# A change to a kernel

A Trainium2 kernel in raw Bass. Each change is traced through the code before it is run; then its result is given, and at the end why.

## The inputs

From the reference program:

~~~python
kernel_name = 'mk_flamingo_gated_d2_seqx_r4_36c070'
~~~

The reference program's inputs, by name, type and shape:

~~~text
x: float32 [8, 256, 512]
ctx_2048: float32 [8, 256, 512]
g_xattn: float32 [2]
g_ffn: float32 [2]
L0_ffn_w_gate_up: float32 [4096, 512]
L0_ffn_w_proj: float32 [512, 2048]
L1_xattn_q_w: float32 [512, 512]
L1_xattn_q_b: float32 [512]
L1_xattn_k_w: float32 [512, 512]
L1_xattn_k_b: float32 [512]
L1_xattn_v_w: float32 [512, 512]
L1_xattn_v_b: float32 [512]
L1_xattn_k_img_w: float32 [512, 512]
L1_xattn_k_img_b: float32 [512]
L1_xattn_v_img_w: float32 [512, 512]
L1_xattn_v_img_b: float32 [512]
L1_xattn_o_w: float32 [512, 512]
L1_xattn_o_b: float32 [512]
L1_xattn_norm_q_w: float32 [512]
L1_xattn_norm_k_w: float32 [512]
L1_xattn_norm_k_img_w: float32 [512]
L1_ffn_w_norm: float32 [512]
L1_ffn_w_gv: float32 [4096, 512]
L1_ffn_w_out: float32 [512, 2048]
~~~

## The kernel

This version passes the check below. Parts that the changes do not touch are left out, as marked.

~~~python
from collections import namedtuple
from contextlib import ExitStack
import concourse.bass as bass
from concourse import mybir
ALU = mybir.AluOpType
ACT = mybir.ActivationFunctionType
F32 = mybir.dt.float32
BF16 = mybir.dt.bfloat16
F16 = mybir.dt.float16
U16T = mybir.dt.uint16
AX_X = mybir.AxisListType.X
P = 128
D = 512
KD = D // P
HID = 2048
KH = HID // P
NB = 8
S = 256
TB = S // P
NT = NB * TB
NH = 16
DH = D // NH
HH = NH // 2
NG = NH // 4
HV = DH + 1
TRI = S + P
SCALE = float(DH) ** -0.5
W_COLS = KD * 2 * HID + KH * D
UP_AT = KD * 2 * HID
W_STEP = W_COLS // NB
UNIT = W_STEP // 3
LN_EPS = 1e-5
MAGIC = 1.5 * 2.0 ** 23
NEG = -1e30
Sems = namedtuple("Sems", """
    ld_cst ld_gc ld_x0 ld_x1 ld_kt0 ld_kt1 ld_rv0 ld_rv1 ld_w00 ld_w01 ld_w02 ld_w1a ld_w1b ld_wk ld_wk2 ld_wv ld_sel ld_wqo ld_kb ld_row ld_wn
ld_k0 ld_k1 ld_v0 ld_v1 st_kv0 st_kv1 st_out0 st_out1
    own pool_own const gate m_in m_tot m_scl
    a_ve a_rstd a_xn a_xt a_xtr a_sc a_scr a_mhl a_mt a_mtr a_st a_ex a_pv a_pvr a_sum a_sumr a_ot a_otr a_xo
# ... lines 40 to 46 stand in the diff
class Own:
    def __init__(self, sem):
        self.sem, self.n = sem, 0
    def up(self):
        self.n += 1
        return self.sem, 1
    def now(self):
        return self.sem, self.n
class Ring:
    def __init__(self, banks, order):
        self.banks, self.order = banks, order
        assert len(order) % len(banks) == 0
        self.index = {o[0]: k for k, o in enumerate(order) if o}
    def bank(self, name):
        return self.banks[self.index[name] % len(self.banks)]
    def freed(self, name, turn):
        k = self.index[name]
        while True:
            k -= len(self.banks)
            if k < 0:
                k += len(self.order)
                turn -= 1
            if self.order[k]:
                _, sem, n, j, late = self.order[k]
                if turn - late in range(NB):
                    return sem, n * (turn - late) + j + 1
                if turn < -1:
                    return sem, 0
class Places:
    def __init__(self, raised):
        self.raised, self.at, self.last = raised, {}, {}
    def put(self, bank, name, batch):
        sem, n, j, _ = self.raised[name]
        self.at[name, batch] = (bank,) + self.last[bank]
        self.last[bank] = (sem, n * batch + j + 1)
    def turn(self, turn, orders):
        for bank, names in zip((4, 5, 6, 7), orders):
            for name in names.split():
                batch = turn - self.raised[name][3]
                if batch in range(NB) and (name, batch) not in self.at:
                    self.put(bank, name, batch)
# ... lines 88 to 109 left out
def corners(bank):
    return bank[:, 0:2 * S].rearrange("p (a b) -> p a b", a=2)[:, :, 0:P]
def strip(bank, m):
    return corners(bank)[:, :, m * DH:(m + 1) * DH]
def build(nc, x, ctx, ctxT, gates, w0, w1, wkv, wqo, vec, wnorm, wqk, cols, cst, masks, selq, selc, out):
    with ExitStack() as stack:
# ... lines 116 to 121 left out
        KEEP = [("identf", (P,), F32), ("identb", (P,), BF16), ("ones", (DH,), F32), ("gate", (4,), F32), ("tgate", (4,), F32),
                ("minus_half", (4,), F32), ("abs_sum", (24,), F32), ("scl", (24,), F32), ("wscale", (4,), F32), ("mv", (2, 2), F32),
                ("stats", (2, 6), F32), ("ve", (2,), F32), ("rstd", (2,), F32), ("mean", (2,), F32), ("ss", (3, 8), F32),
                ("sm", (3, 4), F32), ("selc", (4, P), BF16), ("trip", (P,), BF16), ("row", (D,), F32), ("qbias", (D,), BF16), ("cols", (12,), F32),
                ("nqk", (4,), F32), ("mvd", (2, 2), F32), ("statsd", (2, 6), F32), ("rstdd", (2,), F32), ("ri", (2,), F32), ("slope", (2,), F32),
                ("shift", (2,), F32), ("smd", (4, 2), F32), ("sv", (2, 2), F32), ("warm", (2,), F32), ("wmax", (16,), F32), ("hs", (4,), F32), ("yv", (2,), F32), ("yi", (2,), F32), ("um", (2, 4), F32), ("so", (2, 2), F32)]
        keep, kept = views(ARENA, KEEP)
        rest = ARENA[:, (kept + 31) // 32 * 8:]
        def area(a, plan):
            v, used = views(a, plan)
            assert used <= a.free_size() * 4, (used, a.free_size() * 4, plan)
            return v
        bufA = area(rest, [("wkv", (2, KD * D), F32), ("xn", (TB, D), F32), ("QT", (2 * KD, S), F32), ("KT", (2 * KD, S), F32),
                           ("RV", (2 * TB, D), F32), ("PT", (8, TRI), F32), ("OT", (KD, S), F32), ("tmp", (TB, D), F32), ("kv", (2, D), F32),
                           ("block", (P,), BF16), ("maskS", (4, P), BF16), ("maskT", (4, P), BF16), ("selq", (2, P), BF16), ("count", (2, DH), F32),
                           ("NM", (TB, NH), F32), ("MHL", (2 * TB, P), BF16), ("MTA", (2, S), BF16), ("rec", (TB, NH), F32)])
        w1f = W1[:, :].bitcast(F32)
        scrA = area(w1f, [("raw0", (3, UNIT), F32), ("raw1", (2, UNIT), F32), ("a", (4, UNIT), BF16), ("sg", (4, UNIT), BF16),
                          ("s", (3, UNIT), BF16), ("t", (UNIT,), BF16), ("m", (UNIT,), BF16),
                          ("SS", (2, S), F32)])
        pre = area(W0[:, :].bitcast(F32), [("cst", (2 * P,), F32), ("masks", (8 * P,), F32), ("selq", (2 * P,), F32), ("selc", (4 * P,), F32)])
        below, CT = rest[:, 0:rest.free_size() - KD * S], rest[:, rest.free_size() - KD * S:].rearrange("p (k s) -> p k s", k=KD)
        bufB = area(below, [("wqo", (2, KD * D), F32), ("xn", (TB, D), F32), ("XT", (4, KD * S), F16), ("SG", (2, D), F32), ("h", (3, D), F32),
                            ("HX", (6, D), F16), ("acc", (2, D), F32), ("sq", (2, D), F32), ("raw", (2, 1024), F32), ("pos", (1024,), BF16),
                            ("neg", (1024,), BF16), ("row", (D,), F32), ("left", (D,), F32)])
# ... lines 147 to 153 stand in the diff
        vbs = bufB["left"].rearrange("p (k c) -> p k c", k=KD)
        bufC = area(below, [("wqo", (2, KD * D), F32), ("F", (TB, D), F32), ("xn", (TB, D), F32), ("PT", (8, 2 * S), F32), ("OT", (KD, S), F32),
                            ("UT", (KH * P,), BF16), ("U16", (HID,), BF16), ("q16", (TB, D), BF16), ("QQ", (TB, D), BF16), ("SG", (2, D), F32),
                            ("h", (TB, D), F32), ("K0", (TB, D), F32), ("sq", (D,), BF16), ("NM", (TB, NH), F32)])
        bufC.update(area(bufC["K0"].rearrange("p a b -> p (a b)"), [("wn", (D,), F32), ("rec", (S,), F32), ("MT", (S,), BF16),
                                                                          ("MHL", (TB, P), BF16)]))
        bufC.update({n + "16": v for n, v in area(below, [("wqo", (2, KD * D), F32), ("F", (TB, 2 * D), U16T), ("xn", (TB, 2 * D), U16T)]).items()})
        CT16 = CT.rearrange("p k s -> p (k s)").bitcast(U16T).rearrange("p (k s) -> p k s", k=KD)
        diag = scrA["raw0"][:, 0, 0:P]
        bank = stack.enter_context(nc.psum_tensor("bank", [P, 8, 512], F32))
        banks = [bank[:, n, :] for n in range(8)]
        kv_store = nc.dram_tensor("kv_store", (NB, 2, TB, P, D), F32, kind="Internal").ap()
        s = Sems(*[stack.enter_context(nc.semaphore("s_" + name)) for name in Sems._fields])
        late = 1
        by_bank = (2, 3, 0, 1)
        def scores_of(first):
            return [(f"sc{g}", s.a_scr, 4, g, late) for g in (first, first + 1)]
        def probs_of(j, first):
            return [(f"pr{g}", s.a_ex, 16, 4 * g + by_bank.index(j), late) for g in (first, first + 1)]
        kv = [[(f"kv{i}", s.a_kvr, 4, i, late * (i // 2))] for i in range(4)]
        gs = [("gs0", s.a_s, 3, 0, 0), ("gs1", s.a_s, 3, 1, late), ("gs2", s.a_s, 3, 2, late)]
        ringA = [Ring([banks[0]], scores_of(0) + [("mt0", s.a_mtr, 2, 0, late)] + scores_of(2) + [("mt1", s.a_mtr, 2, 1, late)]),
                 Ring([banks[1]], scores_of(0) + [("ot2", s.a_otr, 3, 0, 2)] + kv[0] + scores_of(2) + kv[1]),
                 Ring([banks[2]], scores_of(0) + gs[1:3] + scores_of(2) + gs[0:1]),
                 Ring([banks[3]], scores_of(0) + gs[1:3] + scores_of(2) + gs[0:1]),
# ... lines 179 to 186 left out
        raised = {"mt": (s.c_mtr, 1, 0, 1)}
        for j in range(8):
            raised[f"g{j}"], raised[f"v{j}"] = (s.d_sg, 8, j, 3), (s.d_u, 8, j, 3)
        for g in range(NG):
            raised[f"w{g}"] = (s.c_pvr, 4, g, 1)
        for k in range(2):
            for name, sem, lag in (("kt", s.c_ktr, 0), ("pq", s.c_qn, 0), ("xt", s.c_xtr, -1), ("po", s.c_xo, 2), ("y", s.d_res, 3)):
                raised[f"{name}{k}"] = (sem, 2, k, lag)
            raised[f"tq{k}"] = (s.c_qtr, 4, 2 * k + 1, 0)
        raised["ua"], raised["uv"], raised["z"] = (s.d_lasta, 0, 0, 3), (s.d_lastv, 0, 0, 3), (s.d_res, 2, 1, 3)
        raised["bs"], raised["vb"] = (s.b_me, 1, 0, 0), (s.c_vor, 1, 0, 0)
        places = Places(raised)
        places.last = {4: (s.a_pvr, 2 * NB), 5: (s.a_otr, 3 * NB - 2), 6: (s.b_xy, 2 * NB - 1), 7: (s.b_xy, 2 * NB),
                       2: (s.b_sg, 8 * NB - 1), 3: (s.b_h, 8 * NB - 1)}
        for b in range(NB):
            if b:
                places.put(4, "bs", b - 1)
            if b == 2:
                places.put(5, "vb", 0)
        for name in ("xt", "pq", "kt"):
            places.put(4, name + "0", 0)
            places.put(5, name + "1", 0)
        for n, name, batch in ((2, "tq0", 0), (3, "tq1", 0), (5, "xt0", 1), (4, "xt1", 1), (5, "bs", NB - 1)):
            places.put(n, name, batch)
        places.turn(1, ("pq0 w0 xt0", "pq1 w1 xt1", "mt w2", "w3"))
        places.turn(2, ("pq0 po0 w0", "po1 w1", "pq1 w2", "mt w3"))
        places.turn(3, ("g0 v1 g3", "v0 po1 v3", "", ""))
# ... lines 214 to 220 stand in the diff
        ends = ([("po0", c), ("po1", c), ("y1", a)] + [(f"{what}{j}", b) for j in range(8) for what in "gv"]
                + [(f"{what}{j}", c) for j in range(4) for what in "gv"] + [("y0", b)]
                + [(f"{what}{j}", c) for j in range(4, 8) for what in "gv"]
                + [("y1", b), ("y0", c), ("y1", c), ("ua", c), ("uv", c), ("z", c)])
        for k, (name, batch) in enumerate(ends):
            places.put((0, 1, 2, 3, 4, 6, 7, 5)[k % 8], name, batch)
        def bank_c(name, batch):
            n, sem, value = places.at[name, batch]
            return banks[n], sem, value
        def keys_of(f):
            return bufW["K"] if f else bufC["K0"]
        def xt_half(f, what):
            return bufB["XT"][:, 2 * (f % 2) + what, :].rearrange("p (k s) -> p k s", k=KD)
        def parts_of(what, t):
            return bufB["parts"][:, what, :].rearrange("p (k t c) -> p t k c", t=TB, c=P)[:, t, :, :]
        def xn_of(t):
            return bufB["xn"][:, t, :].rearrange("p (k c) -> p k c", c=P)
        def hx(q, what):
            return bufB["HX"][:, 2 * (q % 3) + what, :]
        UT = {(d, t): bufC["UT"] for d in range(NB) for t in range(TB)}
        QQ = {d: bufC["QQ"] for d in range(NB)}
        for t in range(TB):
            UT[NB - 1, t] = bufC["PT"][:, 2 * t:2 * t + 2, :].rearrange("p a b -> p (a b)").bitcast(BF16)
        UT[NB - 2, 1] = bufC["PT"][:, 5:7, :].rearrange("p a b -> p (a b)").bitcast(BF16)
# ... lines 245 to 247 left out
        def queries16(f):
            return bufC["xn16"] if f > 2 else bufW["uq16"]
        def staged16(f):
            return bufC["F16"] if f > 2 else bufW["uk16"]
# ... lines 252 to 259 left out
        def sync_program(sp):
# ... lines 261 to 265 left out
            def load_keys(f):
                if f < NB:
                    sp.wait_ge(s.a_st, max(0, 16 * (f - 1)))
                    sp.dma_start(bufA["KT"][:, f % 2 * KD:(f % 2 + 1) * KD, :], ctxT[:, f * KD * S:(f + 1) * KD * S]
# ... lines 270 to 275 left out
            def load_w0(n):
                if n < 3 * NB:
                    sp.wait_ge(s.a_sg, max(0, n - 2))
                    sp.dma_start(scrA["raw0"][:, n % 3, :], w0[:, n * UNIT:(n + 1) * UNIT]
                                 ).then_inc((s.ld_w00, s.ld_w01, s.ld_w02)[n % 3], 16)
            def load_w1(n):
                if n < 3 * NB:
                    sp.wait_ge(s.a_abs, max(0, n - 1))
                    sp.dma_start(scrA["raw1"][:, n % 2, :], w1[:, n * UNIT:(n + 1) * UNIT]).then_inc((s.ld_w1a, s.ld_w1b)[n % 2], 16)
# ... lines 285 to 293 left out
            sp.dma_start(keep["row"], vec[:, 0:D]).then_inc(s.ld_kb, 16)
# ... lines 295 to 331 left out
            def load_keys_of(f):
                sp.wait_ge(s.st_kv0, 32 * (f + 1))
                sp.wait_ge(s.st_kv1, 32 * (f + 1))
                sp.wait_ge(s.c_ks, max(0, 2 * (f - 1)))
# ... lines 336 to 349 left out
            sp.dma_start(bufB["row"], vec[:, D:2 * D]).then_inc(s.ld_row, 16)
            for n in range(3 * NB):
                if n == 6:
                    sp.wait_ge(s.c_bias, 1)
                    sp.dma_start(bufB["row"], vec[:, 2 * D:3 * D]).then_inc(s.ld_row, 16)
# ... lines 355 to 359 left out
                sp.dma_start(bufB["raw"][:, n % 2, :], w1[:, n * UNIT:(n + 1) * UNIT]).then_inc((s.ld_w1a, s.ld_w1b)[n % 2], 16)
            def load_values_of(f):
                sp.wait_ge(s.c_pv, 4 * f)
                sp.dma_start(bufW["V"], kv_store[f, 1, :, :, :].rearrange("t p d -> p t d")
                             ).then_inc((s.ld_v0, s.ld_v1)[f % 2], 16)
            def turn_planes(src, done):
                sp.dma_start_transpose(bufW["planes"].rearrange("p a b -> p (a b)").rearrange("p (n s) -> p n s", s=P),
                                       src.rearrange("p a b -> p (a b)")).then_inc(done, 16)
            def turn_keys(f):
                sp.wait_ge(s.c_ks, 2 * f)
# ... lines 370 to 372 left out
                sp.wait_ge(s.c_kd, 16 * (f - 1))
                turn_planes(staged16(f), s.c_kd)
            def turn_queries(f):
                sp.wait_ge(s.c_qs, 2 * f)
                sp.wait_ge(s.c_ktr, 2 * f + 2)
                sp.wait_ge(s.c_qd, 16 * (f - 1))
                turn_planes(queries16(f), s.c_qd)
            def turn_tokens(f):
                sp.wait_ge(s.c_xs, 2 * (f - 3))
                sp.wait_ge(s.c_qtr, 4 * f)
                sp.wait_ge(s.c_xd, 16 * (f - 4))
                turn_planes(bufC["F16"], s.c_xd)
# ... lines 385 to 389 left out
                sp.dma_start_transpose(QQ[d].rearrange("p t (k s) -> p (t k) s", s=P), bufC["q16"].rearrange("p t d -> p (t d)")).then_inc(s.d_qt, 16)
            def turn_u(d, t):
                sp.wait_ge(s.d_u16, 4 * d + 2 * t + 2)
                sp.wait_ge(s.d_ut, 16 * (2 * d + t))
                if 2 * d + t < 2 * NB - 3:
                    sp.wait_ge(s.d_y, 2 * d + t)
                sp.dma_start_transpose(UT[d, t].rearrange("p (k s) -> p k s", s=P), U16[d, t]).then_inc(s.d_ut, 16)
            def store_out(d, t):
                done = (s.st_out0, s.st_out1)[t]
                sp.wait_ge(s.d_res, TB * d + t + 1)
                sp.wait_ge(done, 16 * d)
                sp.dma_start(out[d * TB + t, :, :], xt_of(d, t)).then_inc(done, 16)
            def store_halves(d, t):
                sp.wait_ge(s.st_out1, 16 * d)
                for n in range(2):
                    sp.wait_ge(s.d_res, TB * d + t + n + 1)
                    sp.dma_start(out[d * TB + t, :, half(n)], xt_of(d, t)[:, half(n)]).then_inc(s.st_out1, 16)
            sp.wait_ge(s.b_gu, 8 * NB)
            load_keys_of(1)
            load_values_of(0)
            sp.wait_ge(s.c_kt, 2)
            sp.dma_start(bufC["wn"], wnorm).then_inc(s.ld_wn, 16)
            sp.wait_ge(s.b_w1, 3 * NB)
            sp.wait_ge(s.b_pr, 8 * NB)
            sp.dma_start(bufC["h"].rearrange("p t d -> p (t d)"), wqk).then_inc(s.ld_nq, 16)
# ... lines 415 to 420 stand in the diff
                load_values_of(turn)
            for turn in range(3, NB):
                f, c, d = turn, turn - 2, turn - 3
                if d > 0:
                    store_out(d - 1, 1)
                turn_keys(f)
                turn_u(d, 0)
                if f + 1 < NB:
                    load_keys_of(f + 1)
                turn_q(c)
                turn_queries(f)
                turn_u(d, 1)
                store_out(d, 0)
                if f + 1 < NB:
                    turn_tokens(f + 1)
                load_values_of(f)
            b, c, d = NB - 1, NB - 2, NB - 3
            store_out(d - 1, 1)
            turn_u(d, 0)
            turn_u(d, 1)
            turn_q(c)
            store_out(d, 0)
            store_out(d, 1)
            turn_q(b)
            turn_u(c, 0)
# ... lines 446 to 453 left out
        def tensor_program(pe):
# ... lines 455 to 460 left out
            def a_mask(to, mask):
                for m in range(4):
                    for j in range(4):
                        one = part(keep["identb"], j)[:, j * DH:(j + 1) * DH]
                        pe.matmul(strip(to[j], m), part(mask, j)[:, m, :], doubled(one), start=(m == 0), stop=False, skip_group_check=True)
            def a_scores(b, g):
# ... lines 467 to 476 left out
                for t in range(TB):
                    for j in range(4):
                        mm = pe.matmul(banks[j][:, t * P:t * P + (t + 1) * P], part(QT, j)[:, t * P:(t + 1) * P], part(KT, j)[:, 0:(t + 1) * P],
                                       start=False, stop=(t == 1), skip_group_check=True)
                mm.then_inc(s.a_sc, 1)
            def a_max_turn(turn, b, half):
                pe.wait_ge(*ringA[0].freed(f"mt{half}", turn))
# ... lines 484 to 488 left out
            def a_probs(b, g):
# ... lines 490 to 500 left out
                for kb in range(TB):
                    at, q0 = kb * S, kb * P
                    for j in range(4):
                        pe.matmul(banks[4 + j][:, at:at + S - q0], part(KT, j)[:, q0:q0 + P], part(QT, j)[:, q0:S], start=False, stop=False,
                                  skip_group_check=True)
                for kb in range(TB):
                    at, q0 = kb * S, kb * P
                    for j in by_bank:
                        mm = pe.matmul(banks[4 + j][:, at:at + S - q0], part(SEL, j), part(MT, j)[:, q0:S], start=False, stop=True,
                                       skip_group_check=True)
                        if kb == 1:
                            mm.then_inc(s.a_st, 1)
            def a_weigh(turn, b, half):
# ... lines 514 to 518 left out
                for n in range(2):
                    for kb in range(TB):
                        at, q0 = kb * S, kb * P
                        for j in range(4):
                            c = (2 * half + n) * P + j * DH
                            mm = pe.matmul(part(pv, j)[:, n * S + q0:(n + 1) * S], RV[:, kb, c:c + DH], bufA["PT"][:, 4 * n + j, at:at + S - q0],
                                           start=(kb == 0), stop=(kb == 1), skip_group_check=True)
                mm.then_inc(s.a_pv, 1)
            def a_sum(turn, b, half):
# ... lines 528 to 530 left out
                for n in range(2):
                    for kb in range(TB):
                        at, q0 = kb * S, kb * P
                        for j in range(4):
                            mm = pe.matmul(part(total, j)[:, q0:S], bufA["count"][:, n, :], bufA["PT"][:, 4 * n + j, at:at + S - q0],
                                           start=(kb == 0 and n == 0), stop=(kb == 1 and n == 1), skip_group_check=True)
# ... lines 537 to 553 left out
            def a_project(turn, b, i, ks=range(KD)):
# ... lines 555 to 560 left out
                if at != 5 and ks[0] == 0:
                    pe.wait_ge(*ringA[at].freed("kv0" if (b, i) == (NB - 1, 3) else f"kv{i}", turn))
                for k in ks:
# ... lines 564 to 566 left out
                if ks[-1] == KD - 1:
# ... lines 568 to 581 left out
            def b_gate_up(b, p, parts=(0, 1), sides=(0, 1)):
# ... lines 583 to 592 left out
                for part_ in parts:
                    bank, col, done = banks[first + part_], part_ * HID + 2 * p * P, (s.b_g, s.b_gu)[part_]
                    for i in sides:
                        for k in range(KD):
                            at = k * 2 * HID + col + i * P
                            pe.matmul(bank[:, i * S:(i + 1) * S], W0[:, at:at + P], xt_half(b, 0)[:, k, :], start=(k == 0), stop=False)
                            mm = pe.matmul(bank[:, i * S:(i + 1) * S], W0[:, at:at + P], xt_half(b, 1)[:, k, :], start=False, stop=(k == KD - 1))
                    if i:
                        mm.then_inc(done, 1)
            def m_weights():
# ... lines 603 to 605 left out
                for j in range(4):
                    pe.matmul(part(banks[0], j)[:, 0:P], keep["ones"], diag, start=True, stop=True, skip_group_check=True)
                for j in range(4):
                    mm = pe.matmul(part(banks[0], j)[:, P:P + 24], keep["ones"], keep["abs_sum"], start=True, stop=True, skip_group_check=True)
# ... lines 610 to 667 left out
                else:
                    m_weights()
                    b_gate_up(0, 0, (1,), (0,))
                a_probs(b, 3)
            def b_project(b, p):
                q = 8 * b + p
                if b == 0:
                    pe.wait_ge(s.a_r, 2 * NB + p + 1)
                pe.wait_ge(s.b_hl, q + 1)
                for t in range(TB):
                    if p == 0:
                        pe.wait_ge(*((s.b_xy, 2 * b - 1 + t) if b else (s.a_otr, 3 * NB - 1 + t)))
                    for i in range(2):
                        m = 2 * p + i
                        for what in range(2):
                            mm = pe.matmul(banks[6 + t], hx(q, what)[:, i * S + t * P:i * S + (t + 1) * P], W0[:, UP_AT + m * D:UP_AT + (m + 1) * D],
                                           start=(m == 0 and what == 0), stop=(m == KH - 1 and what == 1))
                mm.then_inc(s.b_pr, 1)
            def b_sum_squares(b):
                to, sem, value = bank_c("bs", b)
                pe.wait_ge(sem, value)
                pe.wait_ge(s.b_fold, b + 1)
                for t in range(TB):
                    mm = pe.matmul(to[:, 2 * t:2 * t + 2], bufB["acc"][:, b % 2, t * P:(t + 1) * P], keep["ones"][:, 0:2], start=True, stop=True)
                mm.then_inc(s.b_ss, 1)
# ... lines 693 to 702 stand in the diff
            def c_project_q(f, t, ks=range(KD)):
                pe.wait_ge(s.ld_wqo, 16)
                pe.wait_ge(s.c_xtr, 2 * f + (t + 1 if f < 4 else TB))
                mm = c_product(f"pq{t}", f, CT, t, "q", ks)
                if ks[-1] == KD - 1:
                    mm.then_inc(s.c_pjq, 1)
            def c_project_out(b, t, ks=range(KD)):
                pe.wait_ge(s.c_pvr, 4 * b + 4)
                mm = c_product(f"po{t}", b, bufC["OT"], t, "o", ks)
                if ks[-1] == KD - 1:
                    mm.then_inc(s.c_po, 1)
            def c_value_bias():
                to, sem, value = bank_c("vb", 0)
                pe.wait_ge(sem, value)
                pe.wait_ge(s.c_vb, 1)
                pe.wait_ge(s.ld_wqo, 16)
                for k in range(KD):
                    mm = pe.matmul(to, vbs[:, k, :], WQ["o"][:, k, :], start=(k == 0), stop=(k == KD - 1))
                mm.then_inc(s.c_vo, 1)
            def c_turn(name, f, src, made, n, done):
                for k in range(2):
                    to, sem, value = bank_c(f"{name}{k}", f)
                    pe.wait_ge(sem, value)
                    pe.wait_ge(made, n)
                    turned(to, [src[:, t, c * P:(c + 1) * P] for c in (2 * k, 2 * k + 1) for t in range(TB)], keep["identf"]).then_inc(done, 1)
# ... lines 728 to 731 left out
            def c_turn_x(f):
                src = bufC["xn"] if f else bufC["F"]
                for t in range(TB):
                    to, sem, value = bank_c(f"xt{t}", f)
                    pe.wait_ge(sem, value)
                    pe.wait_ge(s.c_xn, 2 * f + t + 1)
                    turned(to, [src[:, t, k * P:(k + 1) * P] for k in range(KD)], keep["identf"]).then_inc(s.c_xt, 1)
            def c_scores(b, g):
                QT, KT = (bufW[n][:, b % 2 * KD + g, :] for n in ("QT", "KT"))
# ... lines 741 to 746 left out
                for t in range(TB):
                    for j in range(4):
                        mm = pe.matmul(banks[j][:, t * S:(t + 1) * S], part(QT, j)[:, t * P:(t + 1) * P], part(KT, j),
                                       start=(t == 0), stop=(t == 1), skip_group_check=True)
                mm.then_inc(s.c_sc, 1)
            def c_max_turn(b):
                to, sem, value = bank_c("mt", b)
                pe.wait_ge(sem, value)
# ... lines 755 to 758 left out
            def c_probs(b, g):
                QT, KT = (bufW[n][:, b % 2 * KD + g, :] for n in ("QT", "KT"))
                pe.wait_ge(s.c_mtr, b + 1)
                pe.wait_ge(s.c_scr, 4 * b + 4)
                for j in range(4):
                    pe.wait_ge(s.c_ex, 8 * b + max(0, 2 * (g - 1) + j // 2 + 1))
                    pe.matmul(banks[j].rearrange("p (a b) -> p a b", a=TB), part(keep["selc"], j)[:, g, :], doubled(part(bufC["MT"], j)),
                              start=True, stop=False, skip_group_check=True)
                for kb in range(TB):
                    for j in range(4):
                        mm = pe.matmul(banks[j][:, kb * S:(kb + 1) * S], part(KT, j)[:, kb * P:(kb + 1) * P], part(QT, j),
                                       start=False, stop=(kb == 1), skip_group_check=True)
                        if kb == 1:
                            mm.then_inc(s.c_st, 1)
            def c_weigh(b, g):
                to, sem, value = bank_c(f"w{g}", b)
                pe.wait_ge(sem, value)
                pe.wait_ge((s.ld_v0, s.ld_v1)[b % 2], 16 * (b // 2 + 1))
                pe.wait_ge(s.c_ex, 8 * b + 2 * g + 2)
                for what in range(2):
                    for kb in range(TB):
                        for j in range(4):
                            h = 4 * g + j
                            lhs = keep["ones"] if what else bufW["V"][:, kb, h * DH:(h + 1) * DH]
                            mm = pe.matmul(part(to, j)[:, what * S:(what + 1) * S], lhs, bufC["PT"][:, h % 8, kb * S:(kb + 1) * S],
                                           start=(kb == 0), stop=True, skip_group_check=True)
                mm.then_inc(s.c_pv, 1)
            def d_value_gate(d, j):
                t, n = j // 4, j % 4
                pe.wait_ge(s.d_qt, 16 * (d + 1))
                for name, col, done in ((f"g{j}", HID + n * D, s.d_g), (f"v{j}", n * D, s.d_gu)):
                    to, sem, value = bank_c(name, d)
                    pe.wait_ge(sem, value)
                    for k in range(KD):
                        at = k * 2 * HID + col
# ... lines 794 to 796 left out
            def d_turn_last(d, t):
                for n, name in enumerate(("ua", "uv")):
                    to, sem, value = bank_c(name, d)
                    pe.wait_ge(sem, value)
# ... lines 801 to 803 left out
            def d_out_product(d, t, first=0, end=KH):
                to, sem, value = bank_c(f"y{t}", d)
                pe.wait_ge(sem, value)
# ... lines 807 to 813 left out
            def d_last_product(d, t):
                pe.wait_ge(s.d_lasta, 1)
                for n, name in enumerate((f"y{t}", "z")):
                    to, sem, value = bank_c(name, d)
                    pe.wait_ge(sem, value)
# ... lines 819 to 971 left out
        def scalar_program(act):
            def copy(to, src):
                return act.activation(to, src, ACT.Copy)
# ... lines 975 to 989 left out
            def a_projected(b, i):
# ... lines 991 to 994 left out
                copy(staged(b, i), banks[bank_of_kv(b, i)]).then_inc(s.a_kvr, 1)
# ... lines 996 to 1001 left out
            def a_weighed(b, half):
                act.wait_ge(s.a_ot, 3 * b)
                act.wait_ge(s.a_pv, 2 * b + half + 1)
                copy(bufA["OT"][:, 2 * half:2 * half + 2, :], banks[4].rearrange("p (a b) -> p a b", a=2)).then_inc(s.a_pvr, 1)
            def a_summed(b, half):
                act.wait_ge(s.a_ot, 3 * b)
                act.wait_ge(s.a_sum, 2 * b + half + 1)
                copy(scrA["SS"][:, half, :], banks[5][:, 0:S]).then_inc(s.a_sumr, 1)
            def a_queries(f, t):
                act.wait_ge(s.a_st, max(0, 16 * (f - 1)))
                act.wait_ge(s.a_xt, 2 * f + t + 1)
                copy(bufA["QT"][:, f % 2 * KD:(f % 2 + 1) * KD, t * P:(t + 1) * P], banks[6 + t].rearrange("p (a b) -> p a b", a=KD)
# ... lines 1014 to 1019 left out
            def b_turn_first():
                for t in range(TB):
                    act.wait_ge(s.b_xt, t + 1)
                    copy(xt_half(0, 0)[:, :, t * P:(t + 1) * P], banks[6 + t].rearrange("p (k s) -> p k s", k=KD)).then_inc(s.b_xh, 1)
            def b_high_x(f):
                act.wait_ge(s.b_x, 16 * (f - 1))
                for t in range(TB):
                    act.wait_ge(s.b_xn, 2 * f + t + 1)
                    copy(parts_of(0, t), xn_of(t)).then_inc(s.b_xh, 1)
# ... lines 1029 to 1085 left out
                act.activation(bufB["SG"][:, p % 2, :], banks[2 * ((p + 1) % 2)], ACT.Silu).then_inc(s.b_sg, 1)
            def b_high(b, p):
                q = 8 * b + p
                act.wait_ge(s.b_pr, max(0, q - 2))
                act.wait_ge(s.b_h, q + 1)
                copy(hx(q, 0), bufB["h"][:, q % 3, :]).then_inc(s.b_hh, 1)
            def b_square(b, p):
                q = 8 * b + p
                if q == 0:
                    act.wait_ge(s.a_sum, 2 * NB)
                if p == 0:
                    act.wait_ge(s.b_ss, max(0, b - 1))
                else:
                    act.wait_ge(s.b_acc, max(0, 7 * b + (0, -1)[p - 1] if p < 3 else 7 * b + p - 2))
                act.activation(bufB["sq"][:, p % 2, :] if p else bufB["acc"][:, b % 2, :], bufB["h"][:, q % 3, :], ACT.Square).then_inc(s.b_sq, 1)
            def c_square_k(f, t):
                act.wait_ge((s.ld_k0, s.ld_k1)[f % 2], 16 * (f // 2 + 1))
                act.wait_ge(s.c_kinv, f)
                act.wait_ge(s.c_qss, 2 * f)
                act.wait_ge(s.c_kss, 2 * f + t)
                act.activation(bufC["sq"], keys_of(f)[:, t, :], ACT.Square, accum_out=keep["ss"][:, 2, 2 + t:3 + t]).then_inc(s.c_kss, 1)
            def c_square_q(f, t):
                act.wait_ge(s.c_pjq, 2 * f + t + 1)
                act.wait_ge(s.c_qinv, max(0, 2 * (f - 1) + t + 1))
# ... lines 1110 to 1115 stand in the diff
                    act.wait_ge(s.b_gu, 8 * NB)
                for k in range(2):
                    act.wait_ge(s.c_kt, 2 * f + k + 1)
                    copy(bufW["KT"][:, f % 2 * KD + 2 * k:f % 2 * KD + 2 * k + 2, :], bank_c(f"kt{k}", f)[0].rearrange("p (a b) -> p a b", a=2)
                         ).then_inc(s.c_ktr, 1)
            def c_turn_x(f):
                act.wait_ge(s.c_pjq, 2 * f)
                for t in range(TB):
                    act.wait_ge(s.c_xt, 2 * f + t + 1)
                    copy(CT[:, :, t * P:(t + 1) * P], bank_c(f"xt{t}", f)[0].rearrange("p (k s) -> p k s", k=KD)).then_inc(s.c_xtr, 1)
            def c_part_k(f, t):
                act.wait_ge(s.c_kn, 2 * f + t + 1)
                if f == 1:
                    act.wait_ge(s.b_pr, 8 * NB)
                if f == 2:
                    act.wait_ge(s.c_kd, 16)
                if f > 3:
                    act.wait_ge(s.c_xd, 16 * (f - 3))
                copy(parted(staged16(f), t), halves(bufW["K16"][:, t, :])).then_inc(s.c_ks, 1)
            def c_part_q(f, t):
                act.wait_ge(s.c_qn, 2 * f + t + 1)
                if f == 1:
                    act.wait_ge(s.b_gu, 8 * NB)
                if f == 2:
                    act.wait_ge(s.c_qd, 16)
                if f == 3:
                    act.wait_ge(s.c_xt, 2 * f + 2)
                copy(parted(queries16(f), t), halves(bufC["F16"][:, t, :])).then_inc(s.c_qs, 1)
            def c_part_x(f, t):
                act.wait_ge(s.c_xn, 2 * f + t + 1)
                act.wait_ge(s.c_qs, 2 * (f - 1))
                copy(parted(bufC["F16"], t), halves(bufC["xn16"][:, t, :])).then_inc(s.c_xs, 1)
            def c_join(to, done, each, ks=(0, 1)):
                for k in ks:
                    copy(to[:, 2 * k:2 * k + 2, :].rearrange("p c (s h) -> p h c s", h=2),
                         bufW["planes"].rearrange("p (h c) s -> p h c s", h=2)[:, :, 2 * k:2 * k + 2, :]).then_inc(done, each)
            def c_join_k(f, k):
                act.wait_ge(s.c_st, max(0, 16 * (f - 1)))
                act.wait_ge(s.c_kd, 16 * f)
                c_join(bufW["KT16"][:, f % 2 * KD:(f % 2 + 1) * KD, :], s.c_ktr, 1, (k,))
            def c_join_q(f):
                act.wait_ge(s.c_st, max(0, 16 * (f - 1)))
                act.wait_ge(s.c_qd, 16 * f)
                c_join(bufW["QT16"][:, f % 2 * KD:(f % 2 + 1) * KD, :], s.c_qtr, 2)
            def c_join_x(f):
                act.wait_ge(s.c_pjq, 2 * f)
                act.wait_ge(s.c_xd, 16 * (f - 3))
                c_join(CT16, s.c_xtr, 1)
            def c_turn_q(f):
# ... lines 1165 to 1168 left out
                for c in range(KD):
                    act.wait_ge(s.c_qt, 2 * f + c // 2 + 1)
                    act.activation(bufW["QT"][:, f % 2 * KD + c, :], bank_c(f"tq{c // 2}", f)[0][:, c % 2 * S:(c % 2 + 1) * S], ACT.Copy,
# ... lines 1172 to 1181 left out
            def d_residual(c, t):
                act.wait_ge(s.d_line, c + 1)
                act.wait_ge(s.d_hw, 2 * c + t + 1)
                act.activation(xt_of(c, t), xt_of(c, t), ACT.Identity, scale=keep["slope"][:, t:t + 1], bias=keep["shift"][:, t:t + 1]
                               ).then_inc(s.d_xr, 1)
            def d_gate(d, j):
# ... lines 1188 to 1191 left out
                act.activation(bufC["SG"][:, n % 2, :], bank_c(f"g{j}", d)[0], ACT.Silu, scale=keep["sv"][:, d % 2, t:t + 1]).then_inc(s.d_sg, 1)
            def d_round_u(d, t, n):
                half = bufW["u"][:, t, n * 1024:(n + 1) * 1024]
                act.wait_ge(s.d_so, 2 * d + t + 1)
                act.activation(half, half, ACT.Copy, bias=MAGIC, scale=keep["ss"][:, t, 5:6]).then_inc(s.d_tu, 1)
            def d_turn_last(d, t):
                act.wait_ge(s.d_last, 1)
                copy(UT[d, t][:, 0:1024], as16(bank_c("ua", d)[0], BF16)).then_inc(s.d_lasta, 1)
# ... lines 1200 to 1244 left out
            c_square_k(2, 1)
            c_part_k(2, 0)
            c_part_k(2, 1)
            c_square_q(2, 0)
            c_square_q(2, 1)
            c_join_k(2, 0)
            c_join_k(2, 1)
            c_part_q(2, 0)
            c_part_q(2, 1)
            c_probs(1, 0)
            c_probs(1, 1)
            c_join_q(2)
            c_probs(1, 2)
            c_probs(1, 3)
            warm(ACT.Silu)
            for turn in range(3, NB):
                f, b, c, d = turn, turn - 1, turn - 2, turn - 3
                d_gate(d, 0)
                d_gate(d, 1)
                if turn > 3:
                    c_join_x(f)
                c_square_k(f, 0)
                c_square_k(f, 1)
                d_residual(d, 0)
# ... lines 1269 to 1274 stand in the diff
                c_part_k(f, 1)
                c_square_q(f, 0)
                d_gate(d, 4)
                both(d_round_u, d, 0)
                d_gate(d, 5)
                c_join_k(f, 0)
                d_gate(d, 6)
# ... lines 1282 to 1287 stand in the diff
                c_probs(b, 1)
                c_part_q(f, 1)
                both(d_round_u, d, 1)
                c_probs(b, 2)
                c_probs(b, 3)
                c_join_q(f)
                if f + 1 < NB:
                    c_part_x(f + 1, 0)
                    c_part_x(f + 1, 1)
                warm(ACT.Silu)
            b, c, d = NB - 1, NB - 2, NB - 3
            d_gate(d, 0)
            d_gate(d, 1)
            d_residual(d, 0)
            d_residual(d, 1)
            for j in range(2, 7):
                d_gate(d, j)
            both(d_round_u, d, 0)
            d_gate(d, 7)
            warm(ACT.Exp)
            for g in range(NG):
                c_probs(b, g)
            warm(ACT.Silu)
            both(d_round_u, d, 1)
            d_residual(c, 0)
# ... lines 1313 to 1332 left out
        def vector_program(v):
# ... lines 1334 to 1372 left out
            def a_max_rows(b, half):
                v.wait_ge(s.a_st, max(0, 16 * (b - 1) + 8 * half + 8))
                v.wait_ge(s.a_mt, 2 * b + half + 1)
                v.tensor_copy(bufA["MTA"][:, half, :], as16(banks[0], BF16)[:, 0:S]).then_inc(s.a_mtr, 1)
# ... lines 1377 to 1545 left out
            for m, n in enumerate((KD * 2 * HID * P, KH * D * P)):
# ... lines 1547 to 1573 left out
            def b_fold(b):
                acc = bufB["acc"][:, b % 2, :]
                v.wait_ge(s.b_acc, 7 * (b + 1))
                v.tensor_tensor(acc[:, 0:S], acc[:, 0:S], acc[:, S:2 * S], ALU.add).then_inc(s.b_fold, 1)
            def b_mean(b):
                sums = bank_c("bs", b)[0][:, 0:4].rearrange("p (t n) -> p t n", n=2)[:, :, 0]
                v.wait_ge(s.b_ss, b + 1)
                v.tensor_scalar(keep["yv"], sums, 1.0 / HID, hs[:, 1:2], ALU.mult, ALU.add).then_inc(s.b_me, 1)
# ... lines 1582 to 1595 left out
            def c_scores(b, g):
# ... lines 1597 to 1599 left out
                for t in range(TB):
                    got = v.tensor_reduce(NM[:, t, :, g], bank[:, 0:4, t * S:(t + 1) * S], AX_X, ALU.max, negate=True)
# ... lines 1602 to 1610 left out
            def c_max_rows(b):
                v.wait_ge(s.c_st, 16 * b)
                v.wait_ge(s.c_mt, b + 1)
                v.tensor_copy(bufC["MT"], as16(bank_c("mt", b)[0], BF16)[:, 0:S]).then_inc(s.c_mtr, 1)
# ... lines 1615 to 1617 left out
            def c_norm_q(f, t):
                v.wait_ge(s.c_qinv, 2 * f + t + 1)
                if f:
                    v.wait_ge(s.c_qt, 2)
                    v.wait_ge(s.c_qs, 2 * (f - 1))
                    if f > 2:
                        v.wait_ge(s.c_kd, 16 * f)
                    v.wait_ge(s.c_row, 1)
                    v.scalar_tensor_tensor(out=bufC["F"][:, t, :], in0=bank_c(f"pq{t}", f)[0], scalar=keep["sm"][:, 2, t:t + 1], in1=bufW["wqk"],
# ... lines 1627 to 1629 left out
                v.tensor_scalar(bufC["F"][:, t, :], bank_c(f"pq{t}", f)[0], keep["sm"][:, 2, t:t + 1], None, ALU.mult).then_inc(s.c_qn, 1)
            def c_weigh(b, g):
                to = bank_c(f"w{g}", b)[0]
# ... lines 1633 to 1635 left out
                v.reciprocal(bufC["rec"], to[:, S:2 * S]).then_inc(*own.up())
                v.wait_ge(*own.now())
                v.tensor_tensor(bufC["OT"][:, g, :], to[:, 0:S], bufC["rec"], ALU.mult).then_inc(s.c_pvr, 1)
            def c_add_out(b, t):
                v.wait_ge(s.c_xb, 2 * b + t + 1)
                v.wait_ge(s.c_po, 2 * b + t + 1)
                v.scalar_tensor_tensor(out=xt_of(b, t), in0=bank_c(f"po{t}", b)[0], scalar=keep["tgate"][:, 1:2], in1=xt_of(b, t),
# ... lines 1643 to 1695 left out
            def d_gated(d, j):
                t, n = j // 4, j % 4
                if (d, j) == (0, 0):
                    v.wait_ge(s.c_qd, 32)
# ... lines 1700 to 1702 left out
                v.scalar_tensor_tensor(out=bufW["u"][:, t, n * D:(n + 1) * D], in0=bank_c(f"v{j}", d)[0], scalar=keep["sv"][:, d % 2, t:t + 1],
                                       in1=bufC["SG"][:, n % 2, :], op0=ALU.mult, op1=ALU.mult).then_inc(s.d_u, 1)
            def d_largest(d, j):
                t, n = j // 4, j % 4
                apart = (d, t) == (NB - 1, 1) and n > 1
                if n % 2 or apart:
                    first, m = (n, n - 1) if apart else (n - 1, n // 2)
                    v.wait_ge(s.d_u, 8 * d + j + 1)
                    v.tensor_reduce(keep["um"][:, t, m:m + 1], bufW["u"][:, t, first * D:(n + 1) * D], AX_X, ALU.max, apply_absolute_value=True).then_inc(*own.up())
# ... lines 1712 to 1724 left out
            def d_integers(d, t, n):
                v.wait_ge(s.d_ut, 16 * (2 * d + t - (d > NB - 3 and (d, t) != (NB - 2, 0))))
                v.tensor_scalar(U16[d, t][:, n * 1024:(n + 1) * 1024], bufW["u"][:, t, n * 1024:(n + 1) * 1024], MAGIC, 127.0,
                                ALU.subtract, ALU.min).then_inc(s.d_u16, 1)
            def d_half_integers(d, t):
                first = bufW["u"][:, t, 0:1024]
# ... lines 1731 to 1736 left out
            def d_last_integers(d, t):
# ... lines 1738 to 1740 left out
                v.tensor_copy(UT[d, t][:, 1024:2048], as16(bank_c("uv", d)[0], BF16)).then_inc(s.d_lastv, 1)
            def d_store(d, t):
# ... lines 1743 to 1745 left out
                v.scalar_tensor_tensor(out=xt_of(d, t), in0=bank_c(f"y{t}", d)[0], scalar=keep["so"][:, d % 2, t:t + 1], in1=xt_of(d, t),
                                       op0=ALU.mult, op1=ALU.add).then_inc(s.d_res, 1)
            def d_store_halves(d, t):
                v.wait_ge(s.d_xr, 2 * d + t + 1)
                v.wait_ge(s.d_so, 2 * d + t + 1)
                for n, name in enumerate((f"y{t}", "z")):
                    v.wait_ge(s.d_y, 2 * d + t + n + 1)
                    at = xt_of(d, t)[:, half(n)]
                    v.scalar_tensor_tensor(out=at, in0=bank_c(name, d)[0][:, half(n)], scalar=keep["so"][:, d % 2, t:t + 1], in1=at,
                                           op0=ALU.mult, op1=ALU.add).then_inc(s.d_res, 1)
            def c_norm_x(f):
                if f > 3:
                    v.wait_ge(s.c_qd, 16 * (f - 1))
# ... lines 1759 to 1763 left out
            def bias_rows(b):
# ... lines 1765 to 1773 left out
                if b == 3:
                    v.wait_ge(s.c_vo, 1)
                    v.wait_ge(s.ld_row, 32)
                    v.tensor_tensor(bufB["row"], bank_c("vb", 0)[0], bufB["row"], ALU.add).then_inc(s.c_vor, 1)
# ... lines 1778 to 1839 left out
            v.wait_ge(s.ld_nq, 16)
            v.tensor_tensor(bufW["wqk"], bufC["h"][:, 0, :], bufC["h"][:, 1, :], ALU.mult).then_inc(s.c_row, 1)
# ... lines 1842 to 1987 left out
        def pool_program(pool):
            def inverse_root(to, src, n):
                return pool.tensor_tensor(to, src, keep["minus_half"][:, 0:n], ALU.pow)
# ... lines 1991 to 2090 left out
def arrays_of(inputs):
# ... lines 2092 to 2111 left out
    a = {
        "x": f["x"].reshape(NT, P, D),
        "ctx": f["ctx_2048"].reshape(NT, P, D),
        "ctxT": f["ctx_2048"].transpose(2, 0, 1).reshape(KD, P, NB, S).transpose(1, 2, 0, 3).reshape(P, -1),
        "gates": np.broadcast_to(gates, (P, 4)),
        "w0": np.concatenate([on_parts(f["L0_ffn_w_gate_up"]), on_parts(f["L0_ffn_w_proj"])], axis=1),
        "w1": np.concatenate([on_parts(f["L1_ffn_w_gv"]), on_parts(f["L1_ffn_w_out"])], axis=1),
        "wkv": np.concatenate([on_parts(f[f"L1_xattn_{n}_w"]) for n in ("k_img", "v_img")], axis=1),
        "wqo": np.concatenate([on_parts(f[f"L1_xattn_{n}_w"]) for n in ("q", "o")], axis=1),
        "vec": np.broadcast_to(np.concatenate(rows), (P, 3 * D)),
# ... lines 2122 to 2124 left out
        "wqk": np.broadcast_to(np.concatenate([f["L1_xattn_norm_q_w"], f["L1_xattn_norm_k_img_w"]]), (P, 2 * D)),
# ... lines 2126 to 2130 left out
def kernel(**inputs):
# ... lines 2132 to 2140 left out
    return r.results[0]["out_0"].reshape(NB, S, D)
~~~

## The check

Each version is built for the chip and then run in the instruction-level simulator with its race detector on. The run must end, and the outputs must be finite and agree with the reference within bounds. A version can fail by a data race, a semaphore race, a deadlock, NaN or inf, wrong values, a read of memory that it has not written, or a refusal by the build. The simulator fills memory that was never written with NaN and refuses most reads of bytes that still belong to an earlier tile.

## Change 1, to the kernel above

~~~diff
--- before.py
+++ after.py
@@ -40,7 +40,7 @@
     a_kb a_ab a_sg a_gs a_s a_r a_abs a_kv a_kvr
     b_ve b_rstd b_xn b_xt b_xh b_xl b_x b_g b_gu b_sg b_h b_sq b_acc b_fold b_ss b_me b_inv b_hh b_hl b_pr b_xy b_neg b_w1
     c_ve c_rstd c_xn c_xt c_xtr c_kss c_kinv c_kn c_kt c_ktr c_sc c_scr c_mhl c_mt c_mtr c_st c_ex
-    c_ks c_kd c_qs c_qd c_xs c_xd c_row ld_nq
+    c_ks c_kd c_qs c_qd c_xs c_xd c_row c_pb ld_nq ld_qb
     c_pv c_pvr c_pjq c_qss c_qinv c_qn c_qt c_qtr c_po c_xo c_const c_vb c_vo c_vor c_bias c_xb
     d_st d_line d_hw d_xr d_tq d_q d_sv d_qt d_g d_gu d_sg d_u d_so d_tu d_u16 d_ut d_last d_lasta d_lastv d_y d_res
 """.split())
@@ -147,7 +147,7 @@
         bufB["parts"] = CT.rearrange("p k s -> p (k s)").bitcast(F16).rearrange("p (w n) -> p w n", w=2)
         w0f = W0[:, :].bitcast(F32)
         bufW = area(w0f, [("K", (TB, D), F32), ("KT", (2 * KD, S), F32), ("QT", (2 * KD, S), F32), ("V", (TB, D), F32),
-                          ("u", (TB, HID), F32), ("planes", (2 * KD, S), U16T), ("wqk", (D,), F32)])
+                          ("u", (TB, HID), F32), ("planes", (2 * KD, S), U16T), ("wqk", (D,), F32), ("bias", (D,), F32)])
         bufW.update({n + "16": v for n, v in area(w0f, [("K", (TB, 2 * D), U16T), ("KT", (2 * KD, 2 * S), U16T), ("QT", (2 * KD, 2 * S), U16T)]).items()})
         for n, name in enumerate(("uq16", "uk16")):
             bufW[name] = bufW["u"][:, 0, n * TB * D:(n + 1) * TB * D].bitcast(U16T).rearrange("p (a b) -> p a b", a=TB)
@@ -214,7 +214,7 @@
         places.put(4, "xt0", 3)
         places.put(5, "xt1", 3)
         for turn in range(3, NB):
-            places.turn(turn, ("g0 v1 g3 pq0 v6 w0 y0", "v0 po1 v3 g4 v5 g7 w2", "po0 g2 v4 v7 pq1 w1 w3", "g1 v2 g5 g6 mt y1"))
+            places.turn(turn, ("g0 v1 g3 pq0 v6 pq1 w1 w3", "v0 po1 v3 g4 v5 g7 w2", "po0 g2 v4 v7 w0 y0", "g1 v2 g5 g6 mt y1"))
         places.turn(NB, ("g0 v1 g3 v5 v7 w1 w3", "v0 v3 g6 g7 y0", "po0 g2 g4 g5 mt w0", "g1 v2 v4 v6 po1 w2"))
         places.last.update({n: (s.c_ex, 8 * NB) for n in range(4)})
         a, b, c = NB - 3, NB - 2, NB - 1
@@ -415,6 +415,8 @@
             for turn in range(1, 3):
                 turn_keys(turn)
                 load_keys_of(turn + 1)
+                if turn == 1:
+                    sp.dma_start(bufW["bias"], vec[:, D:2 * D]).then_inc(s.ld_qb, 16)
                 turn_queries(turn)
                 if turn == 2:
                     turn_q(0)
@@ -693,10 +695,15 @@
             WQ = {o: bufC["wqo"][:, n, :].rearrange("p (k d) -> p k d", k=KD) for n, o in enumerate("qo")}
             def c_product(name, f, src, t, w, ks=range(KD)):
                 to, sem, value = bank_c(name, f)
-                pe.wait_ge(sem, value)
+                biased = w == "q" and f > 2
+                if biased:
+                    pe.wait_ge(s.c_pb, 2 * (f - 3) + t + 1)
+                else:
+                    pe.wait_ge(sem, value)
                 for k in ks:
-                    mm = pe.matmul(to, src[:, k, t * P:(t + 1) * P], WQ[w][:, k, :], start=(k == 0), stop=(w == "o" and k == KD - 1))
-                if w == "q" and ks[-1] == KD - 1:
+                    mm = pe.matmul(to, src[:, k, t * P:(t + 1) * P], WQ[w][:, k, :], start=(k == 0 and not biased),
+                                   stop=((w == "o" or biased) and k == KD - 1), skip_group_check=biased)
+                if w == "q" and ks[-1] == KD - 1 and not biased:
                     pe.wait_ge(s.c_bias, 1)
                     mm = pe.matmul(to, keep["trip"], keep["qbias"], start=False, stop=True)
                 return mm
@@ -1110,6 +1117,11 @@
                 act.wait_ge(s.c_kss, 2 * f + 2)
                 act.wait_ge(s.c_qss, 2 * f + t)
                 act.activation(bufC["sq"], bank_c(f"pq{t}", f)[0], ACT.Square, accum_out=keep["ss"][:, 2, t:t + 1]).then_inc(s.c_qss, 1)
+            def c_put_bias(f, t):
+                to, sem, value = bank_c(f"pq{t}", f)
+                act.wait_ge(s.ld_qb, 16)
+                act.wait_ge(sem, value)
+                copy(to, bufW["bias"]).then_inc(s.c_pb, 1)
             def c_turn_k(f):
                 act.wait_ge(s.c_st, max(0, 16 * (f - 1)))
                 if f == 0:
@@ -1269,6 +1281,7 @@
                 d_residual(d, 1)
                 d_gate(d, 2)
                 d_gate(d, 3)
+                c_put_bias(f, 0)
                 if turn == 3:
                     c_turn_x(3)
                 c_part_k(f, 0)
@@ -1282,6 +1295,7 @@
                 c_join_k(f, 1)
                 d_gate(d, 7)
                 warm(ACT.Exp)
+                c_put_bias(f, 1)
                 c_probs(b, 0)
                 c_part_q(f, 0)
                 c_square_q(f, 1)
~~~

### Trace

1. The diff, hunk by hunk.
- Sems gains `c_pb` and `ld_qb`.
- `bufW` gains `("bias", (D,), F32)` at the end of W0's fp32 view.
- From turn 3 on, bank 4's list becomes `g0 v1 g3 pq0 v6 pq1 w1 w3` and bank 6's becomes `po0 g2 v4 v7 w0 y0`. So pq1 moves from bank 6 to 4, w1 and w3 go with it, and w0 and y0 move the other way.
- SP loads `vec[:, D:2 * D]` into `bufW["bias"]` in turn 1, with `ld_qb` +16.
- `c_product` for w == "q" and f > 2 waits on `c_pb` in place of the bank's own wait, uses start=False throughout, and drops the bias matmul.
- ScalarE gains `c_put_bias(f, t)`, which waits for `ld_qb` and for the bank's (sem, value), copies the bias into the bank and raises `c_pb`.
- `c_put_bias(f, 0)` is called after `d_gate(d, 3)` and before `if turn == 3: c_turn_x(3)`.
- `c_put_bias(f, 1)` is called after `warm(ACT.Exp)` and before `c_probs(b, 0)`.

2. Space in W0. In bytes per partition: K 2·512·4 = 4096, KT 8·256·4 = 8192, QT 8192, V 4096, u 2·2048·4 = 16384, planes 8·256·2 = 4096, wqk 2048. That is 47104, and bias adds 2048 to give 49152. W0's allocation is in a left-out line. W_COLS = 4·2·2048 + 16·512 = 24576, and at two bytes each that is 49152, an exact fit if W0 holds W_COLS bf16 columns. The assert is `used <= a.free_size() * 4`, so equality is allowed.

3. Does the bias load land on W0 bytes still in use as weights? The last 2048 bytes belong to the up/projection weights that `b_project` reads. Before the turn loop SP has passed `sp.wait_ge(s.b_gu, 8 * NB)` and `sp.wait_ge(s.b_pr, 8 * NB)`. Every matmul that reads W0 in phase B is therefore complete. Nothing else in bufW overlaps the new tail, and the reader waits `ld_qb` >= 16, which one DMA reaches.

4. Operand legality. `copy(to, bufW["bias"])` is a ScalarE activation from fp32 SBUF [P, 512] to one fp32 PSUM bank. The Trainium skill's PSUM page allows ScalarE writes of 4-byte dtypes, so this is legal.

5. Accumulation onto an engine's write. The same page says ScalarE writes neither set nor clear `has_written`, and a matmul without first_mm adds only where the bit is set. In turns 4 and later the bank's tenant before pq0 is g3, a full [128, 512] product, and before pq1 it is v6, also full. Their loops are in left-out lines, but each accumulates over the whole bank, so the bits are set and the bias is added. Turn 3 differs, so its tenants are listed next.

6. Tenants of bank 4 up to pq0 of batch 3. The code runs `places.turn(3, ("g0 v1 g3", "v0 po1 v3", "", ""))`, giving g0, v1, g3 of batch 0 on bank 4. Next is `places.put(4, "xt0", 3)`. `put` sets `self.last[bank] = (sem, n * batch + j + 1)`, and raised["xt0"] is (s.c_xtr, 2, 0, -1). So last[4] = (c_xtr, 2·3 + 0 + 1) = (c_xtr, 7).
The loop then begins with turn 3. g0, v1, g3 of batch 0 are skipped because they are already in `self.at`. pq0 has lag 0, so batch 3 is placed: at["pq0", 3] = (4, c_xtr, 7).

7. What does `c_put_bias(3, 0)` wait for? `to, sem, value = bank_c("pq0", 3)` yields c_xtr and 7, and `act.wait_ge(sem, value)` is on ScalarE's own queue. Who raises c_xtr to 7?
- `c_turn_x(f)` on ScalarE raises it once per t, two per f.
- `c_join_x(f)`, also on ScalarE, raises it through `c_join(CT16, s.c_xtr, 1)` and runs only for `turn > 3`.
- On TensorE, `c_turn_x` raises `c_xt`, not `c_xtr`.
Batches 0, 1 and 2 bring it to 6. The seventh increment is the t = 0 copy of `c_turn_x(3)`. The reader `pe.wait_ge(s.c_xtr, 2 * f + (t + 1 if f < 4 else TB))` agrees: for f = 3, t = 0 it needs 7.

8. Where is `c_turn_x(3)` issued? ScalarE's turn 3 reads `d_gate(d, 2)`, `d_gate(d, 3)`, `c_put_bias(f, 0)`, then `if turn == 3: c_turn_x(3)`. So the increment lies behind the wait in the same program. Could an earlier left-out line have issued it too? A second call would raise c_xtr twice for one batch and break the count of two per batch that `c_project_q` uses. The printed guarded call is batch 3's copy.
ScalarE's queue is strict FIFO and its sequencer runs the stream in order, so nothing behind the wait can begin. ScalarE stands at c_xtr = 6, waiting for 7.

9. Could another engine free it? TensorE fills xt0 of batch 3 and raises `c_xt`, but that meets only the wait inside `c_turn_x(3)`. No other printed instruction raises `c_xtr`. TensorE's `c_project_q(3, 0)` then waits for c_pb >= 1, which comes after the blocked copy. VectorE and SP stall on later ScalarE semaphores. The cycle is ScalarE on itself.

10. Turns 4 to 7 for completeness. There at["pq0", f] is (d_sg, 8d + 4), which `d_gate(d, 3)` raised just before, so the same placement closes there. For pq1 the wait is v6's d_u at 8d + 7, raised by VectorE. Its inputs are SG of gate 6, issued before `d_gate(d, 7)`, and a product on TensorE, so no printed line makes a cycle there.

11. A second suspicion, in turn 3. The preceding tenant xt0 is four transposes of 128 columns. If each carries first_mm, only the last 128 columns keep set bits and the bias would be overwritten elsewhere. The body of `turned` is left out, so this stays open. It would be met only after the stall.

12. Weighing. The space, load order and operand checks close. The wait at step 7 cannot be met on any schedule, since its only increment follows it on the same in-order engine, and it comes before any output of the later turns. The possible loss of bias in step 11 ranks behind it. The forecast is a hang in turn 3 at `c_put_bias(3, 0)`.

Verdict before the run: it deadlocks (chance of passing: 3 in 100).

### Result

The version deadlocked.

~~~text
DeadlockException: Deadlock detected!
simulate(): machine quiescent with 6 timeline(s) still parked — deadlock:
  Core 0: ACT waits for an instruction of its own.
  Core 0: ACT is stuck at I-2695 (Activation, kernel.py:981): s_c_xtr (Sem191) is 6 and must be >= 7. ACT I-2698 (Activation, kernel.py:981) would add 1, but comes 2 instructions after this wait, on the same engine; 9 more instructions would add to it.
  Core 0: SP is stuck at I-410 (EventSemaphore, just before kernel.py:366): s_c_ks (Sem204) is 4 and must be >= 6. ACT I-2702 (Activation, kernel.py:981) would add 1, but comes 4 instructions after I-2695, where ACT is stuck; 9 more instructions would add to it.
  Core 0: PE is stuck at I-10398 (EventSemaphore, just before kernel.py:704): s_c_xtr (Sem191) is 6 and must be >= 7. ACT I-2698 (Activation, kernel.py:981) would add 1, but comes 2 instructions after I-2695, where ACT is stuck; 9 more instructions would add to it.
  Core 0: DVE is stuck at I-14705 (EventSemaphore, just before kernel.py:1717): s_d_gu (Sem239) is 4 and must be >= 5. PE I-10413 (Matmult, kernel.py:801) would add 1, but comes 13 instructions after I-10398, where PE is stuck; 59 more instructions would add to it.
  Core 0: PL is stuck at I-861 (EventSemaphore, just before kernel.py:2030): s_c_qss (Sem217) is 6 and must be >= 7. ACT I-2709 (Activation, kernel.py:1119) would add 1, but comes 8 instructions after I-2695, where ACT is stuck; 9 more instructions would add to it.
~~~

## Trying a fix

Steps 7 and 8 found it: I-2695 is `c_put_bias(3, 0)`, and its missing `s_c_xtr` 7 comes from I-2698, `c_turn_x(3)`. Placing xt0 on bank 5 gives pq0 g3's `d_sg` 4 and also settles step 11's risk; reordering the two calls would leave that risk.

~~~diff
--- before.py
+++ after.py
@@ -212,5 +212,5 @@
         places.turn(2, ("pq0 po0 w0", "po1 w1", "pq1 w2", "mt w3"))
         places.turn(3, ("g0 v1 g3", "v0 po1 v3", "", ""))
-        places.put(4, "xt0", 3)
+        places.put(5, "xt0", 3)
         places.put(5, "xt1", 3)
         for turn in range(3, NB):
~~~

The bias copy now waits for `d_sg` 4, raised earlier on ScalarE, and likely finds g3's bits set. On bank 5, xt0 waits for `d_u` 4 and xt1 for `c_xtr` 7, which needs only the first copy of `c_turn_x(3)`. The values 7 and 8 stay. The remaining risk is the moved w0 and y0, whose order against v7 on VectorE rests on left-out lines; a pass is likelier than not. Chance of passing: 77 in 100.

The patched version passed the check.

The run shows no deadlock and no race, and its outputs agree; the patched version was not run on a chip. The patch cures the fault and keeps all of change 1, but gives up an overlap: with both on bank 5, `xt1` waits for the copy of `xt0`. That g3 sets the written-bits, and so "settles step 11's risk", is likely only: its loop is left out. The order of the two ScalarE calls is another place to mend.

## Why change 1 failed

The deciding rule follows from in-order issue: a wait must not precede, in one engine's stream, the only increment that can meet it. Before the change the wait for pq0's bank stood in `c_product` on TensorE, so ScalarE was free to run `c_turn_x(3)` and meet it. `c_put_bias` moved that wait onto ScalarE. A chip would hang as well (not run): the Trainium skill states that ScalarE's queue is strict FIFO.

The trace in hindsight. The forecast of a hang was right. Steps 6 to 8 decided it: bank 4's previous tenant, its value, and the increment issued behind the wait.

Step 9 is false in "VectorE and SP stall on later ScalarE semaphores": DVE is stuck on s_d_gu, 4 against 5, which PE raises; of the two, only SP's s_c_ks comes from ACT. It is also false in "TensorE's `c_project_q(3, 0)` then waits for c_pb >= 1": PE stops one wait earlier, on s_c_xtr, and never reaches the wait on c_pb. Its "No other printed instruction raises `c_xtr`" is loose: `c_join(CT16, s.c_xtr, 1)`, which step 7 lists, does as well, for batches 4 to 7, also on ScalarE and later.

Steps 2, 5 and 11 rested on left-out lines. The build accepted the space. Step 11's doubt stays open: in the patched version `xt0` no longer precedes pq0 on bank 4, so its run does not test a bias added after those transposes.

To carry over. When a change adds a wait or moves it to another engine, check that the increment it needs is not issued later by the engine that waits. Where the value comes from a bank-placement table, look up the previous tenant for the first trip separately.
